# A change to a kernel

A Trainium2 kernel in raw Bass. Each change is traced through the code before it is run; then its result is given, and at the end why.

## The inputs

From the reference program:

~~~python
kernel_name = 'mk_early_fusion_embed_d2_tok_img768_r4_6aa579'
~~~

The reference program's inputs, by name, type and shape:

~~~text
x: float32 [4, 3, 64, 64]
x_txt: int32 [4, 77]
mask_BS_i0_1: int32 [4, 77]
L0_tok_W0: float32 [64, 48]
L0_tok_b0: float32 [64]
L0_tok_W1: float32 [64, 192]
L0_tok_b1: float32 [64]
L0_tok_W2: float32 [64, 768]
L0_tok_b2: float32 [64]
L0_tok_Wf: float32 [192, 192]
L0_tok_bf: float32 [192]
L0_tok_idx0: int32 [4096]
L0_tok_idx1: int32 [1024]
L0_tok_idx2: int32 [256]
L0_txt_word_emb: float32 [30522, 192]
L0_txt_pos_emb3: float32 [3, 192]
L0_txt_type_emb: float32 [2, 192]
L0_txt_emb_ln_g: float32 [192]
L0_txt_emb_ln_b: float32 [192]
L0_txt_Wq: float32 [2, 192, 192]
L0_txt_bq: float32 [2, 192]
L0_txt_Wk: float32 [2, 192, 192]
L0_txt_bk: float32 [2, 192]
L0_txt_Wv: float32 [2, 192, 192]
L0_txt_bv: float32 [2, 192]
L0_txt_Wo: float32 [2, 192, 192]
L0_txt_bo: float32 [2, 192]
L0_txt_ln1_g: float32 [2, 192]
L0_txt_ln1_b: float32 [2, 192]
L0_txt_W1: float32 [2, 192, 768]
L0_txt_b1: float32 [2, 768]
L0_txt_W2: float32 [2, 768, 192]
L0_txt_b2: float32 [2, 192]
L0_txt_ln2_g: float32 [2, 192]
L0_txt_ln2_b: float32 [2, 192]
L0_txt_Wg: float32 [192, 192]
L0_txt_bg: float32 [192]
L0_txt_pos_emb2: float32 [128, 192]
L0_txt_type_emb2: float32 [2, 192]
L0_txt_norm_g: float32 [192]
L0_txt_norm_b: float32 [192]
L0_attn_Wq: float32 [192, 192]
L0_attn_bq: float32 [192]
L0_attn_Wk: float32 [192, 192]
L0_attn_bk: float32 [192]
L0_attn_Wv: float32 [192, 192]
L0_attn_bv: float32 [192]
L0_attn_Wo: float32 [192, 192]
L0_attn_bo: float32 [192]
L0_ffn_gate_weight: float32 [16, 192]
L0_ffn_Wg: float32 [16, 768, 192]
L0_ffn_Wu: float32 [16, 768, 192]
L0_ffn_Wd: float32 [16, 192, 768]
L0_ffn_Ws_g: float32 [384, 192]
L0_ffn_Ws_u: float32 [384, 192]
L0_ffn_Ws_d: float32 [192, 384]
L1_attn_mu: float32 [12, 192]
L1_attn_val_w: float32 [192, 192]
L1_attn_val_b: float32 [192]
L1_attn_w1: float32 [192, 768]
L1_attn_b1: float32 [768]
L1_attn_w2: float32 [768, 192]
L1_attn_b2: float32 [192]
L1_attn_ln_g: float32 [192]
L1_attn_ln_b: float32 [192]
L1_ffn_Wg: float32 [192, 8]
L1_ffn_W1: float32 [8, 192, 768]
L1_ffn_b1: float32 [8, 768]
L1_ffn_W2: float32 [8, 768, 192]
L1_ffn_b2: float32 [8, 192]
~~~

## The kernel

This version passes the check below. Parts that the changes do not touch are left out, as marked.

~~~python
from contextlib import ExitStack, contextmanager
import concourse.bass as bass
from concourse import mybir
ALU = mybir.AluOpType
ACT = mybir.ActivationFunctionType
AX = mybir.AxisListType
F32 = mybir.dt.float32
I32 = mybir.dt.int32
U32 = mybir.dt.uint32
I8 = mybir.dt.int8
BF16 = mybir.dt.bfloat16
B = 4
# ... lines 13 to 23 left out
ST = SEQ // RT
# ... lines 25 to 49 left out
assert NSB % 2 == 0
# ... lines 51 to 93 left out
def layer_norm(m, name, src, dst, nblk, blk, eps, gamma=None, beta=None, background=None,
# ... lines 95 to 99 left out
    assert tile * tiles == blk
# ... lines 101 to 691 left out
HC = HEADS * HPAD // 128
# ... lines 693 to 857 left out
                s_dn, s_rd, s_sp, s_no, s_pj, s_ad):
            with nc.Block() as block:
                @block.tensor
                def _(pe):
                    for j in range(NBLK):
                        for ch in range(HC):
                            last = nc.tensor.matmul(ps[0:HEADS, j, 0:BLK], w["den"][:, ch, :],
                                                    cx[:, ch, j * BLK:(j + 1) * BLK], start=ch == 0, stop=ch == HC - 1)
                        last.then_inc(s_dn, 1)
                    def spread(j):
                        pe.wait_ge(s_rd, j + 1)
                        for ch in range(HC):
                            if j:
                                pe.wait_ge(s_no, HC * (j - 1) + ch + 1)
                            nc.tensor.matmul(ps[:, 3 + ch, 0:BLK], w["spread"][:, ch * 128:(ch + 1) * 128],
                                             rden[:, j, :], start=True, stop=True).then_inc(s_sp, 1)
                    spread(0)
                    for j in range(NBLK):
                        if j + 1 < NBLK:
                            spread(j + 1)
                        pe.wait_ge(s_no, HC * (j + 1))
                        for c in range(C):
                            if j:
                                pe.wait_ge(s_ad, C * (j - 1) + c + 1)
                            for k in range(HC):
                                last = nc.tensor.matmul(ps[0:Q, 6 + c, 0:BLK], w["o"][:, k, c * Q:(c + 1) * Q],
                                                        cx[:, k, j * BLK:(j + 1) * BLK],
                                                        start=k == 0, stop=k == HC - 1)
                            last.then_inc(s_pj, 1)
                @block.vector
                def _(dve):
                    def recip(j):
                        dve.wait_ge(s_dn, j + 1)
                        nc.vector.reciprocal(rden[:, j, :], ps[0:HEADS, j, 0:BLK]).then_inc(s_rd, 1)
                    def add(j):
                        cols = slice(j * BLK, (j + 1) * BLK)
                        for c in range(C):
                            dve.wait_ge(s_pj, C * j + c + 1)
                            nc.vector.scalar_tensor_tensor(m.h[:, c, cols], ps[0:Q, 6 + c, 0:BLK], w["bo"][:, c:c + 1],
                                                           m.h[:, c, cols], ALU.add, ALU.add).then_inc(s_ad, 1)
                    recip(0)
                    recip(1)
                    for j in range(NBLK):
                        for ch in range(HC):
                            dve.wait_ge(s_sp, HC * j + ch + 1)
                            part = cx[:, ch, j * BLK:(j + 1) * BLK]
                            nc.vector.tensor_tensor(part, part, ps[:, 3 + ch, 0:BLK], ALU.mult).then_inc(s_no, 1)
                        if j + 2 < NBLK:
                            recip(j + 2)
                        if j:
                            add(j - 1)
                    add(NBLK - 1)
def attention0_step(m, w, bufs, front, weigh):
    nc, ps = m.nc, m.ps
    qs, ks, negm, mdiff, mparts, negmt, ve, p, parts, vals, cx = bufs
    pf = p[:, :, :, :, :].bitcast(F32)
    stacked = (qs, ks)
    FRONT_BANKS = 3
    CTX = 7
    stacks = [[("s", 4 * ch + h, i) for h in range(4) for i in range(2)] for ch in range(HC)]
    maxima = [[("m", ch, t, j) for t in range(ST) for j in range(4)] for ch in range(HC)]
    units = list(stacks[0])
    for ch in range(1, HC):
        for k in range(4):
            mx, st = maxima[ch - 1][3 * k:3 * k + 3], stacks[ch][2 * k:2 * k + 2]
            units += [mx[0], mx[1], st[0], mx[2], st[1]]
    units += maxima[HC - 1]
    owner, nth, done = [], [], {"act": 0, "dve": 0}
    for f, u in enumerate(units):
        who = "act" if u[0] == "s" and (f % 3 or weigh is None and f % 2) else "dve"
        owner.append(who)
        done[who] += 1
        nth.append(done[who])
    emptied_by = lambda who, wanted: max([nth[f] for f, u in enumerate(units) if owner[f] == who and wanted(u)],
                                         default=0)
    weights = []
    for ch in range(HC):
        below = [("b", ch, i) for i in range(2 * ST)]
        weights += below[:2] + ([("w", ch - 1)] if ch else []) + below[2:]
    weights.append(("w", HC - 1))
# ... lines 938 to 948 stand in the diff
        index = {u: f for f, u in enumerate(units)}
        if front:
            fcols = bass.ds(front[0] * SEQ, SEQ)
            fq = front[1]
        if weigh:
            wcols = bass.ds(weigh[0] * SEQ, SEQ)
            wq = weigh[1]
        def empty_stack(copy, u):
            _, h, i = u
            f = index[u]
            copy(stacked[i][:, fq, h, :], ps[0:STACK, f % FRONT_BANKS, 0:SEQ]).then_inc(s_empty[owner[f]], 1)
        with nc.Block() as block:
            @block.tensor
            def _(pe):
                def free_bank(f):
                    if f >= FRONT_BANKS:
                        g = f - FRONT_BANKS
                        pe.wait_ge(s_empty[owner[g]], nth[g])
                for u in order:
                    if u[0] == "s":
                        _, h, i = u
                        c, hh = divmod(h, HQ)
                        free_bank(index[u])
                        for k in range(PARTS):
                            o = (hh * PARTS + k) * STACK
                            last = nc.tensor.matmul(ps[0:STACK, index[u] % FRONT_BANKS, 0:SEQ],
                                                    w["stack"][:, i, o:o + STACK], parts[:, i, k, c, fcols],
                                                    start=k == 0, stop=k == PARTS - 1)
                        last.then_inc(s_f, 1)
                    elif u[0] == "m":
                        _, ch, t, j = u
                        h = 4 * ch + j
                        free_bank(index[u])
                        if t == 0:
                            for who in ("act", "dve"):
                                pe.wait_ge(s_empty[who], emptied_by(who, lambda v, h=h: v[:2] == ("s", h)) or 1)
                        nc.tensor.matmul(ps[0:RT, index[u] % FRONT_BANKS, 0:SEQ], qs[:, fq, h, t * RT:(t + 1) * RT],
                                         ks[:, fq, h, :], start=True, stop=True).then_inc(s_f, 1)
                    elif u[0] == "b":
                        _, ch, i = u
                        t, pair = divmod(i, 2)
                        v = ch * 2 * ST + i
                        if v >= 2:
                            pe.wait_ge(s_p, v - 1)
                        for j in range(2):
                            h = 4 * ch + 2 * pair + j
                            out = ps[0:RT, 3 + 2 * (v % 2) + j, 0:SEQ]
                            nc.tensor.matmul(out, ks[:, wq, h, t * RT:(t + 1) * RT], qs[:, wq, h, :],
                                             start=True, stop=False)
                            last = nc.tensor.matmul(out, w["pick"][:, h, :], negmt[:, wq, :],
                                                    start=False, stop=True)
                        last.then_inc(s_bl, 1)
                    elif u[0] == "w":
                        ch = u[1]
                        pe.wait_ge(s_p, 2 * ST * (ch + 1))
                        if ch == 0:
                            pe.wait_ge(s_vl, 1)
                        else:
                            pe.wait_ge(s_cr, ch)
                        for t in range(ST):
                            for j in range(4):
                                last = nc.tensor.matmul(ps[HPAD * j:HPAD * (j + 1), CTX, 0:SEQ],
                                                        ve[:, t, 4 * ch + j, :], pf[:, ch % 2, t, j, :],
                                                        start=t == 0, stop=t == ST - 1)
                        last.then_inc(s_pv, 1)
                    else:
                        pe.wait_ge(s_mc, 4)
                        for t in range(ST):
                            last = nc.tensor.matmul(ps[0:PARTS * HEADS, 0, t * RT:(t + 1) * RT],
                                                    mparts[:, t, :, :].rearrange("p k h -> p (k h)"),
                                                    w["ident"][:, :], start=True, stop=True)
                        last.then_inc(s_nt, 1)
            @block.scalar
            def _(act):
                for u in order:
                    if u == ("b", 0, 3):
                        nc.scalar.copy(ve[:, :, :, 0:DH], vals[:, bass.ds(weigh[0] * ST, ST), :]
                                       .rearrange("p t (h d) -> p t h d", d=DH)).then_inc(s_vl, 1)
                    if u[0] == "s" and owner[index[u]] == "act":
                        act.wait_ge(s_f, index[u] + 1)
# ... lines 1029 to 1043 left out
            def _(dve):
                for u in order:
                    if u[0] == "s" and owner[index[u]] == "dve":
                        dve.wait_ge(s_f, index[u] + 1)
                        empty_stack(nc.vector.tensor_copy, u)
                    elif u[0] == "m":
                        _, ch, t, j = u
                        dve.wait_ge(s_f, index[u] + 1)
                        nc.vector.tensor_reduce(negm[:, t, 4 * ch + j:4 * ch + j + 1],
                                                ps[0:RT, index[u] % FRONT_BANKS, 0:SEQ], AX.X, ALU.max,
                                                negate=True).then_inc(s_fd, 1)
                        if u == units[-1]:
# ... lines 1056 to 1063 left out
def pick_tokens(m, x_rows, y_rows, ids, vals, wgu, wd, gw, first_weights):
    nc, ps = m.nc, m.ps
    with ExitStack() as ctx:
# ... lines 1067 to 1080 left out
        with signals(nc, "pk", "loaded", "score", "sig", "turned", "rows", "zero", "stored", "gu", "silu", "up", "hid",
                     "down", "downc", "round", "order", "best", "topf") as (
# ... lines 1083 to 1721 left out
def run_blocks(m, xs, xr, slots, ys, owner):
# ... lines 1723 to 1725 left out
    assert TURNS * AHEAD == NSB
# ... lines 1727 to 2058 left out
~~~

## The check

Each version is built for the chip and then run in the instruction-level simulator with its race detector on. The run must end, and the outputs must be finite and agree with the reference within bounds. A version can fail by a data race, a semaphore race, a deadlock, NaN or inf, wrong values, a read of memory that it has not written, or a refusal by the build. The simulator fills memory that was never written with NaN and refuses most reads of bytes that still belong to an earlier tile.

## Change 1, to the kernel above

~~~diff
--- before.py
+++ after.py
@@ -938,11 +938,12 @@
     order = []
     f_list, w_list = (list(units) if front else []), (list(weights) if weigh else [])
     while f_list or w_list:
-        n = 5 if len(f_list) > len(maxima[-1]) else 3
+        n = 4 if len(f_list) > len(maxima[-1]) else 2
         order += f_list[:n] + w_list[:1]
         f_list, w_list = f_list[n:], w_list[1:]
     if front:
         order.insert(len(order) - 1 if weigh else len(order), ("t",))
+        assert order.index(("t",)) > order.index(units[-1])
     with signals(nc, "a0", "front", "emptied_act", "emptied_dve", "mchain", "negT", "vals", "below", "weights", "ctx",
                  "ctx_read") as (s_f, s_fa, s_fd, s_mc, s_nt, s_vl, s_bl, s_p, s_pv, s_cr):
         s_empty = {"act": s_fa, "dve": s_fd}
~~~

### Trace

1. The diff, in order.
   - `n = 4 if len(f_list) > len(maxima[-1]) else 2` replaces 5 and 3. It alters only how front units and weigh items interleave in `order`.
   - The new assert compares the position of `("t",)` with that of `units[-1]`. It emits no instruction.
   - No buffer, bank, shape or semaphore changes. Since `order` drives the queues, everything in the two lists is shifted relative to the other list.

2. Sizes. `maxima[ch - 1][3 * k:3 * k + 3]` for k = 0..3 takes 12 maxima, and a channel group has 4·ST, so ST = 3. The earlier block uses banks `3 + ch` and `6 + c`, and the front fits HC = 3; the defining constants are left out, but the bank layout points there. `units` then has 8 + 2·20 + 12 = 60 entries. `weights` has 18 "b" and 3 "w", so 21.

3. Is every entry still emitted when both lists are present? Trip 1 takes units 0..3 and ("b",0,0), leaving 56 and 20. Trip 7 takes units 24..27. After trip 12, 48 are taken and 12 are left; 12 > 12 is false, so n = 2. Six more trips empty `f_list` at trip 18. Trips 19, 20 and 21 add only weigh items. All 81 are kept, and each list keeps its own order. The old code needed 10 + 4 = 14 trips, so the front now ends later.

4. Does the insertion of "t" still fall after the last unit? The last entry is ("w",2), from trip 21, and `order.insert(len(order) - 1 ...)` places "t" just before it. `units[-1]` stands in trip 18, so the assert holds. With HC = 2 the counts would be 40 and 14: 7 + 6 = 13 front trips against 14, still safe. With `weigh` None, `order` is `units` plus "t" at the end, safe too. With `front` None, the assert is not reached and the order is the same as before.

5. Can a front bank be overwritten early? `free_bank(f)` waits on `s_empty[owner[g]]` for `nth[g]`, g = f − 3. Owners and counts derive from `enumerate(units)`, not from `order`. Unit 3 waits for unit 0, unit 30 for 27, unit 59 for 56. ACT and DVE walk units in the same relative order, so the n-th increment still belongs to the same unit. Each semaphore has one incrementing engine: `s_fa` ACT, `s_fd` DVE.

6. Could the new interleaving close a cycle between queues? PE at a front unit waits for units three earlier, or for stacks of head h, all earlier in `units`. For ("m",0,0,0), heads' stacks lie in `stacks[0]`. PE at "b" number v waits `s_p >= v - 1`, so work on v − 2 or before. PE at ("w",0) waits 6 on `s_p` and `s_vl`, whose copy is issued at ("b",0,3), earlier in `weights`. ("w",1) waits `s_cr >= 1`. The printed consumers wait on PE for their own item only: `s_f >= index[u] + 1`. Each of these waits therefore points to the same or an earlier place in `order`, whatever the mix. ACT's exponentials and the context read are in omitted lines; their own waits are not visible.

7. Does front work meet weigh work in memory when moved? Front uses banks 0..2, "b" uses `3 + 2 * (v % 2) + j`, banks 3..6, and "w" uses bank 7. Front writes `qs`/`ks` at `fq` and weigh reads at `wq`, which the arguments keep as separate slots; the callers are not printed. `ve` and `pf` are only weigh-side in the printed lines. The `p` reuse at ch = 2 follows ("w",0) in an unchanged list.

8. "t" writes bank 0 and reads `mparts`. Unit 57 was the last in bank 0. PE waits `s_mc >= 4`, produced by the chain DVE starts at `units[-1]`, after its earlier reductions. Fewer weigh items now separate unit 59 from "t": three instead of seven. Does anything lean on that gap? The `s_mc` wait covers the writes, so a shorter gap costs only time. ACT's stack copies from bank 0 were already waited for by later units through `free_bank`.

9. Numbers computed are the same: accumulation groups stay unbroken inside one item, and `start`/`stop` flags are unchanged. Groups of different items are in different banks.

10. Weighing: the riskiest place is the "t" matmul into bank 0, now closer to the last maximum; `pe.wait_ge(s_mc, 4)` closes it, and trip 18 against 21 keeps the assert true. The remaining doubt is in the omitted ACT and DVE lines. The forecast is that the version passes.

Verdict before the run: it passes the check (chance of passing: 93 in 100).

### Result

The version passed the check.

## Why change 1 passed

A near version deadlocked:

~~~text
DeadlockException: Deadlock detected!
simulate(): machine quiescent with 19 timeline(s) still parked — deadlock:
  core 0 I-2600: parked on SemWait { wait: SyncWait { sync_type: semaphore, id: 217, ant_name: Some("a0_mchain"), wait_mode: sem_ge_imm, wait_value: Some(4), wait_reg: None }, receive_overhead_ns: 29 }
  core 0 I-2676: parked on SemWait { wait: SyncWait { sync_type: semaphore, id: 218, ant_name: Some("a0_negT"), wait_mode: sem_ge_imm, wait_value: Some(1), wait_reg: None }, receive_overhead_ns: 8 }
[cut]
~~~

From that version to this one:

~~~diff
--- before.py
+++ after.py
@@ -939,9 +939,10 @@
     f_list, w_list = (list(units) if front else []), (list(weights) if weigh else [])
     while f_list or w_list:
-        n = 4 if len(f_list) > len(maxima[-1]) else 1
+        n = 4 if len(f_list) > len(maxima[-1]) else 2
         order += f_list[:n] + w_list[:1]
         f_list, w_list = f_list[n:], w_list[1:]
     if front:
         order.insert(len(order) - 1 if weigh else len(order), ("t",))
+        assert order.index(("t",)) > order.index(units[-1])
     with signals(nc, "a0", "front", "emptied_act", "emptied_dve", "mchain", "negT", "vals", "below", "weights", "ctx",
                  "ctx_read") as (s_f, s_fa, s_fd, s_mc, s_nt, s_vl, s_bl, s_p, s_pv, s_cr):
~~~

The place most easily broken is `order.insert(len(order) - 1 if weigh else len(order), ("t",))`. It puts ("t",) before the last entry, which is safe only if that entry is a weigh item. PE at ("t",) runs `pe.wait_ge(s_mc, 4)`, and DVE begins the remaining work at `if u == units[-1]:`, after the last maximum. PE must therefore issue the last unit before ("t",).

The slices imply ST = 3. With HC = 3, inferred from the bank layout, there are 60 units and 21 weigh items. With n = 4 then 2, units end in trip 12 + 6 = 18, so ("w", 2) is last and ("t",) follows unit 59.

In the near version, n = 4 then 1 needs 12 + 12 = 24 trips. Trips 22 to 24 add only units 57 to 59, so ("t",) lands before unit 59. PE waits for `s_mc` while DVE waits for unit 59, which stands behind it on PE. The message shows `a0_mchain` parked at 4 and `a0_negT` parked at 1. The waiter on `a0_negT` is not printed, and is likely held up behind the same cycle. With HC = 2 the counts would be 19 trips against 14, the same fault.

The rule comes from the code, and the message confirms it. The assert emits nothing; the value 2 cures the order, and the assert would reject such an order at build.

The trace in hindsight. Steps 3, 4 and 8 decided it: units end in trip 18 of 21, and ("t",) waits on a chain that starts at `units[-1]`. The recounts hold: 60 and 21 entries, 14 old front trips, 13 against 14 for HC = 2, and three weigh items instead of seven between unit 59 and ("t",). One sentence is false, the last of step 9: groups of different items do share banks (units f and f + 3, "b" items v and v + 2, every "w" in bank 7, and ("t",) in bank 0 with the front units). What keeps them apart is that PE issues each item whole and waits before it reuses a bank, so the forecast is not affected.

Steps 2 (ST and HC inferred), 6 and 7 (ACT waits, callers) and 8 (the body of the `s_mc` chain) rested on left-out lines. The pass settles for the simulator that the new interleaving closes no cycle there and raises no reported race; it does not settle this for a chip.

To carry over. When a change alters how two work lists are interleaved and an entry is inserted relative to the end of the merged list, count the trips of each list and check that the inserted entry still follows the item whose result it waits for.
